# Rescheduling of weight quantisation, weight transposes and context splitting across engines in a gated cross-attention and quantised FFN block, with one PSUM bank reassignment and a longer warm-up

A Trainium2 kernel in raw Bass, reviewed for correctness before it was run.

## The reference

~~~python
import numpy as np
import jax
import jax.numpy as jnp
def _softmax(x, axis=-1):
    return jax.nn.softmax(x, axis=axis)
def _gelu(x):
    return jax.nn.gelu(x, approximate=True)
def _silu(x):
    return jax.nn.silu(x)
def _sigmoid(x):
    return jax.nn.sigmoid(x)
def _layernorm(x, axis=-1, eps=1e-05):
    m = jnp.mean(x, axis=axis, keepdims=True)
    v = jnp.var(x, axis=axis, keepdims=True)
    return (x - m) / jnp.sqrt(v + eps)
def _scatter_add(tgt, idx, src, axis=0):
    return tgt.at[idx].add(src)
def _segment_sum(src, seg, n):
    return jax.ops.segment_sum(src, seg, n)
kernel_name = 'mk_flamingo_gated_d1_seqx_r8_2db9c7'
def setup_inputs(seed: int=0):
    np.random.seed(seed)
    _w = jnp.asarray
    def _rec_inputs():
        import jax
        import jax.numpy as jnp
        _rk = jax.random.key(seed)
        x = -0.000125 + 0.9999 * jax.random.normal(jax.random.fold_in(_rk, 1), (4, 256, 256), jnp.float32)
        _lenS = 256 - jax.random.randint(jax.random.fold_in(_rk, 7), (4,), 0, max(1, 256 // 4) + 1, jnp.int32)
        _lenS2 = 512 - jax.random.randint(jax.random.fold_in(_rk, 8), (4,), 0, max(1, 512 // 4) + 1, jnp.int32)
        _ctx_2048P = jax.random.normal(jax.random.fold_in(_rk, 11), (4, 16, 256), jnp.float32)
        _ctx_2048c = jax.random.dirichlet(jax.random.fold_in(_rk, 511), 0.3 * jnp.ones((16,), jnp.float32), (4, 512))
        _ctx_2048t = jnp.einsum('bsk,bkd->bsd', _ctx_2048c, _ctx_2048P)
        _ctx_2048t = _ctx_2048t * jax.lax.rsqrt(jnp.mean(jnp.square(_ctx_2048t)) + 1e-12) * 0.953939
        ctx_2048 = -0.000514642 + 1.00011 * (_ctx_2048t + 0.3 * jax.random.normal(jax.random.fold_in(_rk, 611), (4, 512, 256), jnp.float32))
        _validS = jnp.arange(256)[None, :] < _lenS[:, None]
        _validS2 = jnp.arange(512)[None, :] < _lenS2[:, None]
        _causal = jnp.tril(jnp.ones((256, 256), dtype=bool))
        mask_BxS2_bk0 = jnp.logical_not(jnp.broadcast_to(_validS2[:, :], (4, 512)))
        _g = jax.random.normal(jax.random.fold_in(_rk, 9001), (2, 1), jnp.float32)
        _g = jnp.sign(_g) * jnp.maximum(jnp.abs(_g), 1.0) + (_g == 0) * 1.0
        g_xattn = _g[0]
        g_ffn = _g[1]
        return (x, ctx_2048, mask_BxS2_bk0, g_xattn, g_ffn)
    x, ctx_2048, mask_BxS2_bk0, g_xattn, g_ffn = _rec_inputs()
    def _L0_xattn_setup():
        import jax, jax.numpy as jnp
        import numpy as np
        key = jax.random.key(seed)
        k1, k2, k3 = jax.random.split(key, 3)
        B, S, D, M = (8, 256, 256, 128)
        hidden_states = jax.random.normal(k1, (B, S, D), dtype=jnp.float32)
        memory_tokens = jax.random.normal(k2, (B, M, D), dtype=jnp.float32)
        memory_mask = jax.random.randint(k3, (B, M), 0, 2).astype(jnp.bool_)
        return {'hidden_states': hidden_states, 'memory_tokens': memory_tokens, 'memory_mask': memory_mask}
    _L0_xattn_all = _L0_xattn_setup()
    _L0_xattn_in = {k: v for k, v in _L0_xattn_all.items() if k in ()}
    del _L0_xattn_all
    def _L0_ffn_setup():
        import jax, jax.numpy as jnp
        import numpy as np
        EPS = 1e-05
        def activation_quant(x):
            scale = 127.0 / jnp.clip(jnp.max(jnp.abs(x), axis=-1, keepdims=True), EPS, None)
            return jnp.clip(jnp.round(x * scale), -128.0, 127.0) / scale
        def weight_quant(w):
            scale = 1.0 / jnp.clip(jnp.mean(jnp.abs(w)), EPS, None)
            return jnp.clip(jnp.round(w * scale), -1.0, 1.0) / scale
        def bitlinear(x, w):
            xq = x + jax.lax.stop_gradient(activation_quant(x) - x)
            wq = w + jax.lax.stop_gradient(weight_quant(w) - w)
            return jnp.einsum('bsd,hd->bsh', xq, wq)
        key = jax.random.key(seed)
        k1, k2, k3 = jax.random.split(key, 3)
        B, S, D, H = (4, 256, 256, 1024)
        x = jax.random.normal(k1, (B, S, D), dtype=jnp.float32)
        w1 = jax.random.normal(k2, (H, D), dtype=jnp.float32) * 0.02
        w2 = jax.random.normal(k3, (D, H), dtype=jnp.float32) * 0.02
        return {'x': x, 'w1': w1, 'w2': w2}
    _L0_ffn_all = _L0_ffn_setup()
    _L0_ffn_in = {k: v for k, v in _L0_ffn_all.items() if k in ('w1', 'w2')}
    del _L0_ffn_all
    return {'x': x, 'ctx_2048': ctx_2048, 'mask_BxS2_bk0': mask_BxS2_bk0, 'g_xattn': g_xattn, 'g_ffn': g_ffn, 'L0_ffn_w1': _L0_ffn_in['w1'], 'L0_ffn_w2': _L0_ffn_in['w2']}
def reference(x, ctx_2048, mask_BxS2_bk0, g_xattn, g_ffn, L0_ffn_w1, L0_ffn_w2):
    import jax
    import jax.numpy as jnp
    def _L0_xattn_ref(hidden_states, memory_tokens, memory_mask):
        import jax, jax.numpy as jnp
        import numpy as np
        B, S, D = hidden_states.shape
        scale = 1.0 / jnp.sqrt(jnp.asarray(D, hidden_states.dtype))
        scores = jnp.einsum('bsd,bmd->bsm', hidden_states, memory_tokens) * scale
        neg_inf = jnp.asarray(-1e+30, scores.dtype)
        scores = jnp.where(memory_mask[:, None, :], scores, neg_inf)
        attn = jax.nn.softmax(scores, axis=-1)
        readout = jnp.einsum('bsm,bmd->bsd', attn, memory_tokens)
        valid_b = jnp.any(memory_mask, axis=-1)
        out = jnp.where(valid_b[:, None, None], readout, jnp.zeros_like(readout))
        return out
    def _L0_ffn_ref(x, w1, w2):
        import jax, jax.numpy as jnp
        import numpy as np
        EPS = 1e-05
        def activation_quant(x):
            scale = 127.0 / jnp.clip(jnp.max(jnp.abs(x), axis=-1, keepdims=True), EPS, None)
            return jnp.clip(jnp.round(x * scale), -128.0, 127.0) / scale
        def weight_quant(w):
            scale = 1.0 / jnp.clip(jnp.mean(jnp.abs(w)), EPS, None)
            return jnp.clip(jnp.round(w * scale), -1.0, 1.0) / scale
        def bitlinear(x, w):
            xq = x + jax.lax.stop_gradient(activation_quant(x) - x)
            wq = w + jax.lax.stop_gradient(weight_quant(w) - w)
            return jnp.einsum('bsd,hd->bsh', xq, wq)
        h = bitlinear(x, w1)
        h = jax.nn.gelu(h, approximate=False)
        return bitlinear(h, w2)
    x = x + jnp.tanh(g_xattn[0]) * _L0_xattn_ref(_layernorm(x, axis=-1), ctx_2048, mask_BxS2_bk0)
    x = x + jnp.tanh(g_ffn[0]) * _L0_ffn_ref(_layernorm(x, axis=-1), L0_ffn_w1, L0_ffn_w2)
    return x
_drawn_inputs = setup_inputs
def setup_inputs(seed=0):
    import zlib
    import numpy as np
    out = dict(_drawn_inputs(seed))
    spreads = {}
    factors = {}
    for name, (base, spread) in spreads.items():
        noise = np.random.default_rng([zlib.crc32(name.encode()), seed]).standard_normal(out[name].shape)
        drawn = base * np.exp(spread * noise) if base else spread * noise
        out[name] = jnp.asarray(drawn.astype(out[name].dtype))
    for name, factor in factors.items():
        out[name] = (out[name] * factor).astype(out[name].dtype)
    return out
~~~

## The kernel before

This version passed the check below.

~~~python
from contextlib import ExitStack
import concourse.bass as bass
from concourse import mybir
F32 = mybir.dt.float32
F32R = mybir.dt.float32r
BF16 = mybir.dt.bfloat16
F16 = mybir.dt.float16
I16 = mybir.dt.int16
ALU = mybir.AluOpType
ACT = mybir.ActivationFunctionType
AX = mybir.AxisListType
P = 128
BANK = 512
EPS = 1e-5
QMAX = 127.0
MASKED = 1e30
def gated_block(nc, x, ctx_in, mask, g_xattn, g_ffn, w1, w2, out):
    B, S, D = x.shape
    M = ctx_in.shape[1]
    H = w1.shape[0]
    RT = S // P
    NT = B * RT
    KD = D // P
    MT = M // P
    HT = H // P
    assert RT == 2 and KD == 2 and MT == 4 and M == BANK and H == 2 * BANK and HT == 8 and B == 4
    HBUF = 4
    EBUF = 4
    WARM = 8
    with ExitStack() as stack:
        def sb(name, shape, dt):
            return stack.enter_context(nc.sbuf_tensor(name, shape, dt))
        def ps(name, shape, dt):
            return stack.enter_context(nc.psum_tensor(name, shape, dt))
        def sem(name):
            return stack.enter_context(nc.semaphore(name))
        x_sb = sb("x_sb", [P, NT, D], F32)
        c_sb = sb("c_sb", [P, B, MT, D], F32)
        w1_sb = sb("w1_sb", [P, HT, D], F32)
        w2_sb = sb("w2_sb", [P, KD, H], F32)
        mask_sb = sb("mask_sb", [B, M], mask.dtype)
        ident = sb("ident", [P, P], F32)
        ident16 = sb("ident16", [P, P], F16)
        ones = sb("ones", [P, P], F32)
        batch_row = sb("batch_row", [P, B, P], BF16)
        power = sb("power", [P, RT], F32)
        mask_bias = sb("mask_bias", [P, M], BF16)
        gate_rows = sb("gate_rows", [P, 8], F32)
        valid = sb("valid", [B, 1], F32)
        gates = sb("gates", [P, 8], F32)
        tanh_g = sb("tanh_g", [P, 2], F32)
        gate_b = sb("gate_b", [P, B], F32)
        stats1 = sb("stats1", [P, NT, 6], F32)
        mv1 = sb("mv1", [P, NT, 2], F32)
        var1 = sb("var1", [P, NT], F32)
        rstd1 = sb("rstd1", [P, NT], F32)
        xs = sb("xs", [P, NT, D], F32)
        xsT = sb("xsT", [P, KD, NT * P], F32)
        cT = sb("cT", [P, B, KD, M], F32)
        c_hi = sb("c_hi", [P, B, MT, D], F32R)
        c_lo = sb("c_lo", [P, B, MT, D], F32R)
        neg_max = sb("neg_max", [P, NT], F32)
        row_sum = sb("row_sum", [P, NT], F32)
        E = sb("E", [P, EBUF, M], F32)
        ET_hi = sb("ET_hi", [P, EBUF, MT * P], F32R)
        ET_lo = sb("ET_lo", [P, EBUF, MT * P], F32R)
        inv_sum = sb("inv_sum", [P, NT], F32)
        readout_scale = sb("readout_scale", [P, NT], F32)
        x1 = sb("x1", [P, NT, D], F32)
        stats2 = sb("stats2", [P, NT, 6], F32)
        mv2 = sb("mv2", [P, NT, 2], F32)
        var2 = sb("var2", [P, NT], F32)
        rstd2 = sb("rstd2", [P, NT], F32)
        x1c = sb("x1c", [P, NT, D], F32)
        absmax1 = sb("absmax1", [P, NT], F32)
        amax1 = sb("amax1", [P, NT], F32)
        step1 = sb("step1", [P, NT], F32)
        inv_step1 = sb("inv_step1", [P, NT], F32)
        qscale1 = sb("qscale1", [P, NT], F32)
        descale1 = sb("descale1", [P, NT], F32)
        q1 = sb("q1", [P, NT, D], I16)
        q1T = sb("q1T", [P, KD, NT, P], BF16)
        w_abs = sb("w_abs", [P, 4], F32)
        w_mean = sb("w_mean", [P, 2], F32)
        w_inv = sb("w_inv", [P, 2], F32)
        k2 = sb("k2", [P, 1], F32)
        w1q = sb("w1q", [P, HT, D], I16)
        w2q = sb("w2q", [P, KD, H], I16)
        w1T = sb("w1T", [P, KD, H], BF16)
        w2T = sb("w2T", [P, HT, D], BF16)
        h = sb("h", [P, HBUF, H], F32)
        absmax2 = sb("absmax2", [P, NT], F32)
        step2 = sb("step2", [P, NT], F32)
        qscale2 = sb("qscale2", [P, NT], F32)
        descale2 = sb("descale2", [P, NT], F32)
        q2 = sb("q2", [P, HBUF, H], I16)
        q2T = sb("q2T", [P, HBUF, H], BF16)
        y = x1c
        w_junk = h[:, 0, :]
        w_halves = [[w1_sb[:, 4 * n:4 * n + 4, :].rearrange("p j d -> p (j d)") for n in range(2)],
                    [w2_sb[:, n, :] for n in range(2)]]
        warm = sb("warm", [P, BANK], BF16)
        big = ps("big", [P, 4, BANK], F32)
        tr = ps("tr", [P, 2, BANK], F32)
        po = ps("po", [P, 2, BANK], F32)
        def halves(ap):
            return ap.bitcast(I16)
        x_in = [sem(f"x_in{b}") for b in range(B)]
        c_in = [sem(f"c_in{b}") for b in range(B)]
        w_in = [sem(f"w{i + 1}_in") for i in range(2)]
        mask_in = sem("mask_in")
        g_in = sem("g_in")
        out_done = sem("out_done")
        cleared = sem("cleared")
        warm_ok = sem("warm_ok")
        ones_ok = sem("ones_ok")
        bias_cleared = sem("bias_cleared")
        gate_rows_cleared = sem("gate_rows_cleared")
        ident_ok = sem("ident_ok")
        ident16_ok = sem("ident16_ok")
        rows_ok = sem("rows_ok")
        mask_ok = sem("mask_ok")
        valid_ok = sem("valid_ok")
        gate_rows_ok = sem("gate_rows_ok")
        gates_mm = sem("gates_mm")
        gates_ok = sem("gates_ok")
        tanh_ok = sem("tanh_ok")
        gate_b_ok = sem("gate_b_ok")
        stats1_ok = sem("stats1_ok")
        mv1_ok = sem("mv1_ok")
        var1_ok = sem("var1_ok")
        rstd1_ok = sem("rstd1_ok")
        xs_ok = sem("xs_ok")
        xs_tr = sem("xs_tr")
        xsT_ok = sem("xsT_ok")
        c_tr = sem("c_tr")
        cT_ok = sem("cT_ok")
        c_hi_ok = sem("c_hi_ok")
        c_lo_ok = sem("c_lo_ok")
        scores_mm = sem("scores_mm")
        max_ok = sem("max_ok")
        exp_ok = sem("exp_ok")
        e_tr = sem("e_tr")
        ET_hi_ok = sem("ET_hi_ok")
        ET_lo_ok = sem("ET_lo_ok")
        readout_mm = sem("readout_mm")
        inv_sum_ok = sem("inv_sum_ok")
        readout_scale_ok = sem("readout_scale_ok")
        x1_ok = sem("x1_ok")
        stats2_ok = sem("stats2_ok")
        mv2_ok = sem("mv2_ok")
        var2_ok = sem("var2_ok")
        rstd2_ok = sem("rstd2_ok")
        x1c_ok = sem("x1c_ok")
        absmax1_ok = sem("absmax1_ok")
        amax1_ok = sem("amax1_ok")
        step1_ok = sem("step1_ok")
        inv_step1_ok = sem("inv_step1_ok")
        qscale1_ok = sem("qscale1_ok")
        descale1_ok = sem("descale1_ok")
        q1_ok = sem("q1_ok")
        q1_tr = sem("q1_tr")
        q1T_ok = sem("q1T_ok")
        w_abs_ok = sem("w_abs_ok")
        w_sum_mm = sem("w_sum_mm")
        w_mean_ok = sem("w_mean_ok")
        w_inv_ok = sem("w_inv_ok")
        k2_ok = sem("k2_ok")
        wq_ok = sem("wq_ok")
        w_tr = sem("w_tr")
        wT_ok = sem("wT_ok")
        hidden_mm = sem("hidden_mm")
        gelu_ok = sem("gelu_ok")
        absmax2_ok = sem("absmax2_ok")
        step2_ok = sem("step2_ok")
        qscale2_ok = sem("qscale2_ok")
        descale2_ok = sem("descale2_ok")
        q2_ok = sem("q2_ok")
        q2_tr = sem("q2_tr")
        q2T_ok = sem("q2T_ok")
        ffn_mm = sem("ffn_mm")
        y_ok = sem("y_ok")
        block = stack.enter_context(nc.Block())
        def e_bank(t):
            return tr[:, 1, :] if t % RT == 0 else big[:, 0, :]
        def q1_bank(b):
            return tr[:, 0, :] if b + 1 < B else po[:, 1, :]
        def w_bank(c):
            return tr[:, 0, :] if c == 2 else big[:, 1, :]
        def hidden_banks(t):
            return 2 * ((t + 1) % 2)
        @block.sync
        def _(sp):
            def load_x(b):
                sp.dma_start(x_sb[:, RT * b:RT * b + RT, :],
                             x[b].rearrange("(p i) d -> p i d", i=RT)).then_inc(x_in[b], 16)
            def load_c(b):
                sp.dma_start(c_sb[:, b, :, :],
                             ctx_in[b].rearrange("(p j) d -> p j d", j=MT)).then_inc(c_in[b], 16)
            load_x(0)
            load_c(0)
            sp.dma_start(mask_sb[:, :], mask).then_inc(mask_in, 16)
            load_x(1)
            load_c(1)
            sp.dma_start(w1_sb[:, :, :], w1.rearrange("(j p) d -> p j d", p=P)).then_inc(w_in[0], 16)
            load_x(2)
            load_c(2)
            sp.dma_start(w2_sb[:, :, :], w2.rearrange("(i p) n -> p i n", p=P)).then_inc(w_in[1], 16)
            load_x(3)
            load_c(3)
            for t in range(NT):
                b, i = t // RT, t % RT
                sp.wait_ge(y_ok, t + 1)
                sp.dma_start(out[b].rearrange("(p i) d -> p i d", i=RT)[:, i, :], y[:, t, :]).then_inc(out_done, 16)
            sp.wait_ge(out_done, 16 * NT)
        @block.gpsimd
        def _(pool):
            pool.memset(ident[:, :], 0.0).then_inc(cleared, 1)
            pool.wait_ge(cleared, 1)
            pool.affine_select(out=ident[:, :], in_=ident[:, :], compare_op=ALU.not_equal, fill=1.0, base=0,
                               pattern=[[-1, P]], channel_multiplier=1).then_inc(ident_ok, 1)
            pool.memset(power[:, :], -0.5)
            pool.memset(batch_row[:, :, :], 0.0).then_inc(cleared, 1)
            pool.wait_ge(cleared, 2)
            pool.affine_select(out=batch_row[:, :, :], in_=batch_row[:, :, :], compare_op=ALU.not_equal, fill=1.0,
                               base=0, pattern=[[-1, B], [0, P]], channel_multiplier=1).then_inc(rows_ok, 1)
            def ln1_rstd(b):
                t = slice(RT * b, RT * b + RT)
                pool.wait_ge(mv1_ok, RT * (b + 1))
                pool.tensor_scalar(var1[:, t], mv1[:, t, 1], EPS, float(D), ALU.add, ALU.mult).then_inc(var1_ok, 1)
                pool.wait_ge(var1_ok, b + 1)
                pool.tensor_tensor(rstd1[:, t], var1[:, t], power[:, :], ALU.pow).then_inc(rstd1_ok, 1)
            def split_c_lo(b):
                pool.wait_ge(c_hi_ok, b + 1)
                pool.tensor_tensor(c_lo[:, b, :, :], c_sb[:, b, :, :], c_hi[:, b, :, :].bitcast(F32),
                                   ALU.subtract).then_inc(c_lo_ok, 1)
            def quant1_scales(b):
                t = slice(RT * b, RT * b + RT)
                pool.wait_ge(mv2_ok, RT * (b + 1))
                pool.tensor_scalar(var2[:, t], mv2[:, t, 1], EPS, 1.0, ALU.add, ALU.mult).then_inc(var2_ok, 1)
                pool.wait_ge(var2_ok, b + 1)
                pool.tensor_tensor(rstd2[:, t], var2[:, t], power[:, :], ALU.pow).then_inc(rstd2_ok, 1)
                pool.wait_ge(rstd2_ok, b + 1)
                pool.wait_ge(absmax1_ok, b + 1)
                pool.tensor_tensor(amax1[:, t], absmax1[:, t], rstd2[:, t], ALU.mult).then_inc(amax1_ok, 1)
                pool.wait_ge(amax1_ok, b + 1)
                pool.tensor_scalar(step1[:, t], amax1[:, t], EPS, 1.0 / QMAX, ALU.max, ALU.mult)\
                    .then_inc(step1_ok, 1)
                pool.wait_ge(inv_step1_ok, b + 1)
                pool.tensor_tensor(qscale1[:, t], inv_step1[:, t], rstd2[:, t], ALU.mult).then_inc(qscale1_ok, 1)
            def descale_rows1(b):
                t = slice(RT * b, RT * b + RT)
                pool.wait_ge(step1_ok, b + 1)
                pool.wait_ge(w_mean_ok, 1)
                pool.tensor_scalar(descale1[:, t], step1[:, t], w_mean[:, 0:1], 1.0, ALU.mult, ALU.mult)\
                    .then_inc(descale1_ok, 1)
            ln1_rstd(0)
            pool.wait_ge(mask_in, 16)
            pool.wait_ge(bias_cleared, 1)
            pool.tensor_scalar(mask_bias[0:B, :].rearrange("b (j p) -> b j p", j=MT),
                               mask_sb[:, :].rearrange("b (p j) -> b j p", j=MT),
                               MASKED, -MASKED, ALU.mult, ALU.add).then_inc(mask_ok, 1)
            ln1_rstd(1)
            split_c_lo(0)
            ln1_rstd(2)
            split_c_lo(1)
            quant1_scales(0)
            descale_rows1(0)
            ln1_rstd(3)
            split_c_lo(2)
            quant1_scales(1)
            descale_rows1(1)
            split_c_lo(3)
            quant1_scales(2)
            descale_rows1(2)
            pool.wait_ge(k2_ok, 1)
            for t in range(NT):
                if t == 3:
                    quant1_scales(3)
                    descale_rows1(3)
                pool.wait_ge(step2_ok, t + 1)
                pool.tensor_scalar(descale2[:, t:t + 1], step2[:, t:t + 1], k2[:, :], 1.0, ALU.mult, ALU.mult)\
                    .then_inc(descale2_ok, 1)
        @block.scalar
        def _(act):
            def copy_xsT(b):
                act.wait_ge(xs_tr, b + 1)
                act.activation(xsT[:, :, RT * P * b:RT * P * (b + 1)],
                               tr[:, 0, :].rearrange("p (k r) -> p k r", k=KD), ACT.Copy).then_inc(xsT_ok, 1)
            def copy_cT(b, k):
                act.wait_ge(c_tr, KD * b + k + 1)
                act.activation(cT[:, b, k, :], big[:, 2 + k, :], ACT.Copy).then_inc(cT_ok, 1)
            def split_c_hi(b):
                act.wait_ge(c_in[b], 16)
                act.activation(c_hi[:, b, :, :], c_sb[:, b, :, :], ACT.Copy).then_inc(c_hi_ok, 1)
            def exp(t):
                act.wait_ge(max_ok, t + 1)
                if t >= EBUF:
                    act.wait_ge(e_tr, t - EBUF + 1)
                act.activation(E[:, t % EBUF, :], big[:, t % RT, :], ACT.Exp, bias=neg_max[:, t:t + 1],
                               accum_out=row_sum[:, t:t + 1]).then_inc(exp_ok, 1)
            def split_ET_hi(t):
                act.wait_ge(e_tr, t + 1)
                if t >= EBUF:
                    act.wait_ge(readout_mm, t - EBUF + 1)
                act.activation(ET_hi[:, t % EBUF, :], e_bank(t), ACT.Copy).then_inc(ET_hi_ok, 1)
            def weight_abs(i, half):
                n = 2 * i + half
                act.wait_ge(w_in[i], 16)
                if n > 0:
                    act.wait_ge(w_abs_ok, n)
                act.activation(w_junk, w_halves[i][half], ACT.Abs, accum_out=w_abs[:, n:n + 1])\
                    .then_inc(w_abs_ok, 1)
            def copy_q1T(b):
                act.wait_ge(q1_tr, b + 1)
                act.activation(q1T[:, :, RT * b:RT * b + RT, :],
                               halves(q1_bank(b))[:, 0:RT * KD * P].rearrange(
                                   "p (k i r) -> p k i r", k=KD, i=RT), ACT.Copy).then_inc(q1T_ok, 1)
            def gelu(t):
                act.wait_ge(hidden_mm, t + 1)
                act.wait_ge(descale1_ok, t // RT + 1)
                if t >= HBUF:
                    act.wait_ge(q2_ok, t - HBUF + 1)
                n = hidden_banks(t)
                act.activation(h[:, t % HBUF, :], big[:, n:n + 2, :].rearrange("p a n -> p (a n)"), ACT.Gelu,
                               scale=descale1[:, t:t + 1]).then_inc(gelu_ok, 1)
            def copy_q2T(t):
                act.wait_ge(q2_tr, t + 1)
                if t >= HBUF:
                    act.wait_ge(ffn_mm, t - HBUF + 1)
                act.activation(q2T[:, t % HBUF, :], halves(tr[:, (t + 1) % 2, :]), ACT.Copy).then_inc(q2T_ok, 1)
            act.wait_ge(gate_rows_cleared, 1)
            act.dma_start(gate_rows[0:1, B:B + 1], g_xattn.rearrange("(a n) -> a n", a=1)).then_inc(g_in, 16)
            act.dma_start(gate_rows[0:1, B + 1:B + 2], g_ffn.rearrange("(a n) -> a n", a=1)).then_inc(g_in, 16)
            copy_cT(0, 0)
            copy_cT(0, 1)
            copy_xsT(0)
            split_c_hi(0)
            for b in range(B):
                if b >= 2:
                    copy_q1T(b - 2)
                exp(RT * b)
                if b + 1 < B:
                    split_c_hi(b + 1)
                exp(RT * b + 1)
                if b == 0:
                    act.wait_ge(gates_ok, 1)
                    act.activation(tanh_g[:, :], gates[:, B:B + 2], ACT.Tanh).then_inc(tanh_ok, 1)
                split_ET_hi(RT * b)
                split_ET_hi(RT * b + 1)
                if b + 1 < B:
                    copy_xsT(b + 1)
                    copy_cT(b + 1, 0)
                    copy_cT(b + 1, 1)
                if b < 2:
                    weight_abs(b, 0)
                    weight_abs(b, 1)
            gelu(0)
            copy_q1T(B - 2)
            for t in range(1, NT):
                gelu(t)
                if t == 5:
                    copy_q1T(B - 1)
                if t >= 2:
                    copy_q2T(t - 2)
            copy_q2T(NT - 2)
            copy_q2T(NT - 1)
        @block.vector
        def _(dve):
            def ln1_stats(b):
                dve.wait_ge(x_in[b], 16)
                for t in range(RT * b, RT * b + RT):
                    dve.bn_stats(stats1[:, t, :], x_sb[:, t, :]).then_inc(stats1_ok, 1)
                for t in range(RT * b, RT * b + RT):
                    dve.wait_ge(stats1_ok, t + 1)
                    dve.bn_aggr(mv1[:, t, :], stats1[:, t, :]).then_inc(mv1_ok, 1)
            def normalise(b):
                dve.wait_ge(rstd1_ok, b + 1)
                for t in range(RT * b, RT * b + RT):
                    dve.tensor_scalar(xs[:, t, :], x_sb[:, t, :], mv1[:, t, 0:1], rstd1[:, t:t + 1],
                                      ALU.subtract, ALU.mult).then_inc(xs_ok, 1)
            def row_max(t):
                dve.wait_ge(scores_mm, t + 1)
                dve.tensor_reduce(neg_max[:, t:t + 1], big[:, t % RT, :], AX.X, ALU.max, negate=True)\
                    .then_inc(max_ok, 1)
            def split_ET_lo(t):
                dve.wait_ge(ET_hi_ok, t + 1)
                dve.tensor_tensor(ET_lo[:, t % EBUF, :], e_bank(t), ET_hi[:, t % EBUF, :].bitcast(F32),
                                  ALU.subtract).then_inc(ET_lo_ok, 1)
            def readout_scales(b):
                t = slice(RT * b, RT * b + RT)
                dve.wait_ge(exp_ok, RT * (b + 1))
                dve.reciprocal(inv_sum[:, t], row_sum[:, t]).then_inc(inv_sum_ok, 1)
                dve.wait_ge(inv_sum_ok, b + 1)
                dve.tensor_scalar(readout_scale[:, t], inv_sum[:, t], gate_b[:, b:b + 1], None, ALU.mult)\
                    .then_inc(readout_scale_ok, 1)
            def add_readout(t):
                dve.wait_ge(readout_mm, t + 1)
                if t % RT == 0:
                    dve.wait_ge(readout_scale_ok, t // RT + 1)
                dve.scalar_tensor_tensor(x1[:, t, :], po[:, t % 2, 0:D], readout_scale[:, t:t + 1], x_sb[:, t, :],
                                         ALU.mult, ALU.add).then_inc(x1_ok, 1)
            def ln2_stats(b):
                tiles = range(RT * b, RT * b + RT)
                for t in tiles:
                    dve.wait_ge(x1_ok, t + 1)
                    dve.bn_stats(stats2[:, t, :], x1[:, t, :]).then_inc(stats2_ok, 1)
                for t in tiles:
                    dve.wait_ge(stats2_ok, t + 1)
                    dve.bn_aggr(mv2[:, t, :], stats2[:, t, :]).then_inc(mv2_ok, 1)
                for t in tiles:
                    dve.wait_ge(mv2_ok, t + 1)
                    dve.tensor_scalar(x1c[:, t, :], x1[:, t, :], mv2[:, t, 0:1], None, ALU.subtract)\
                        .then_inc(x1c_ok, 1)
                dve.wait_ge(x1c_ok, RT * (b + 1))
                dve.tensor_reduce(absmax1[:, RT * b:RT * b + RT], x1c[:, RT * b:RT * b + RT, :], AX.X, ALU.max,
                                  apply_absolute_value=True).then_inc(absmax1_ok, 1)
            def invert_step1(b):
                t = slice(RT * b, RT * b + RT)
                dve.wait_ge(step1_ok, b + 1)
                dve.reciprocal(inv_step1[:, t], step1[:, t]).then_inc(inv_step1_ok, 1)
            def quant1(b):
                dve.wait_ge(qscale1_ok, b + 1)
                for t in range(RT * b, RT * b + RT):
                    dve.tensor_scalar(q1[:, t, :], x1c[:, t, :], qscale1[:, t:t + 1], QMAX, ALU.mult, ALU.min)\
                        .then_inc(q1_ok, 1)
            def weight_mean(i):
                dve.wait_ge(w_sum_mm, i + 1)
                dve.tensor_scalar(w_mean[:, i:i + 1], tr[:, 1, 0:1], 1.0 / (H * D), EPS, ALU.mult, ALU.max)\
                    .then_inc(w_mean_ok, 1)
                dve.wait_ge(w_mean_ok, i + 1)
                dve.reciprocal(w_inv[:, i:i + 1], w_mean[:, i:i + 1]).then_inc(w_inv_ok, 1)
            def quant_weight(i, wq, w):
                dve.wait_ge(w_inv_ok, i + 1)
                dve.tensor_scalar(wq[:, :, :], w[:, :, :], w_inv[:, i:i + 1], 1.0, ALU.mult, ALU.min)\
                    .then_inc(wq_ok, 1)
            def copy_wT(c):
                dve.wait_ge(w_tr, c + 1)
                src = halves(w_bank(c))
                if c < 2:
                    dst = w1T[:, :, 4 * P * c:4 * P * (c + 1)]
                    src = src.rearrange("p (k n) -> p k n", k=KD)
                else:
                    dst = w2T[:, :, P * (c - 2):P * (c - 1)]
                    src = src.rearrange("p (j n) -> p j n", j=HT)
                dve.tensor_scalar(dst, src, -1.0, None, ALU.max).then_inc(wT_ok, 1)
            def hidden_absmax(t):
                dve.wait_ge(gelu_ok, t + 1)
                dve.tensor_reduce(absmax2[:, t:t + 1], h[:, t % HBUF, :], AX.X, ALU.max,
                                  apply_absolute_value=True).then_inc(absmax2_ok, 1)
                dve.wait_ge(absmax2_ok, t + 1)
                dve.tensor_scalar(step2[:, t:t + 1], absmax2[:, t:t + 1], EPS, 1.0 / QMAX, ALU.max, ALU.mult)\
                    .then_inc(step2_ok, 1)
                dve.wait_ge(step2_ok, t + 1)
                dve.reciprocal(qscale2[:, t:t + 1], step2[:, t:t + 1]).then_inc(qscale2_ok, 1)
            def quant2(t):
                dve.wait_ge(qscale2_ok, t + 1)
                if t >= HBUF:
                    dve.wait_ge(q2_tr, t - HBUF + 1)
                dve.tensor_scalar(q2[:, t % HBUF, :], h[:, t % HBUF, :], qscale2[:, t:t + 1], QMAX,
                                  ALU.mult, ALU.min).then_inc(q2_ok, 1)
            def add_ffn(t):
                dve.wait_ge(ffn_mm, t + 1)
                dve.wait_ge(descale2_ok, t + 1)
                dve.scalar_tensor_tensor(y[:, t, :], po[:, t % 2, 0:D], descale2[:, t:t + 1], x1[:, t, :],
                                         ALU.mult, ALU.add).then_inc(y_ok, 1)
            dve.memset(warm[:, :], 0.0).then_inc(warm_ok, 1)
            dve.memset(gate_rows[:, :], 0.0).then_inc(gate_rows_cleared, 1)
            dve.memset(mask_bias[:, :], 0.0).then_inc(bias_cleared, 1)
            dve.memset(ones[:, :], 1.0).then_inc(ones_ok, 1)
            ln1_stats(0)
            dve.wait_ge(ident_ok, 1)
            dve.tensor_copy(ident16[:, :], ident[:, :]).then_inc(ident16_ok, 1)
            normalise(0)
            ln1_stats(1)
            dve.wait_ge(mask_in, 16)
            dve.tensor_reduce(valid[:, :], mask_sb[:, :], AX.X, ALU.max).then_inc(valid_ok, 1)
            dve.wait_ge(valid_ok, 1)
            dve.wait_ge(gate_rows_cleared, 1)
            dve.tensor_scalar(gate_rows[0:B, 0:B], ident[0:B, 0:B], valid[:, :], None, ALU.mult)\
                .then_inc(gate_rows_ok, 1)
            normalise(1)
            for b in range(B):
                if b >= 1:
                    ln2_stats(b - 1)
                row_max(RT * b)
                if b + 2 < B:
                    ln1_stats(b + 2)
                if 1 <= b < 3:
                    weight_mean(b - 1)
                row_max(RT * b + 1)
                if b == 0:
                    dve.wait_ge(gates_mm, 1)
                    dve.tensor_copy(gates[:, :], tr[:, 1, 0:8]).then_inc(gates_ok, 1)
                if b == 1:
                    quant_weight(0, w1q, w1_sb)
                if b == 2:
                    quant_weight(1, w2q, w2_sb)
                    dve.tensor_tensor(k2[:, :], w_mean[:, 1:2], tanh_g[:, 1:2], ALU.mult).then_inc(k2_ok, 1)
                if b >= 1:
                    invert_step1(b - 1)
                if b + 2 < B:
                    normalise(b + 2)
                if b == 0:
                    dve.wait_ge(tanh_ok, 1)
                    dve.tensor_scalar(gate_b[:, :], gates[:, 0:B], tanh_g[:, 0:1], None, ALU.mult)\
                        .then_inc(gate_b_ok, 1)
                    dve.wait_ge(gate_b_ok, 1)
                readout_scales(b)
                split_ET_lo(RT * b)
                if b >= 1:
                    quant1(b - 1)
                split_ET_lo(RT * b + 1)
                if 1 <= b < B - 1:
                    copy_wT(b - 1)
                if b == B - 1:
                    copy_wT(2)
                    copy_wT(3)
                add_readout(RT * b)
                add_readout(RT * b + 1)
            for t in range(NT + 2):
                if t < NT:
                    hidden_absmax(t)
                    quant2(t)
                if t == 1:
                    ln2_stats(B - 1)
                if t == 2:
                    invert_step1(B - 1)
                    quant1(B - 1)
                if t >= 2:
                    add_ffn(t - 2)
        @block.tensor
        def _(pe):
            def transpose_xs(b):
                for k in range(KD):
                    for i in range(RT):
                        t = RT * b + i
                        pe.wait_ge(xs_ok, t + 1)
                        last = pe.transpose(tr[:, 0, (k * RT + i) * P:(k * RT + i + 1) * P],
                                            xs[:, t, k * P:(k + 1) * P], ident[:, :])
                last.then_inc(xs_tr, 1)
            def transpose_ctx(b):
                pe.wait_ge(c_in[b], 16)
                if b >= 1:
                    pe.wait_ge(cT_ok, KD * b)
                for k in range(KD):
                    for j in range(MT):
                        last = pe.transpose(big[:, 2 + k, j * P:(j + 1) * P], c_sb[:, b, j, k * P:(k + 1) * P],
                                            ident[:, :])
                    last.then_inc(c_tr, 1)
            def scores(t):
                b = t // RT
                pe.wait_ge(xsT_ok, b + 1)
                if t % RT == 0 and t >= RT:
                    pe.wait_ge(ET_lo_ok, t)
                if t % RT == 1 and 2 <= b:
                    pe.wait_ge(wT_ok, b - 1)
                elif t % RT == 1 and b == 1:
                    pe.wait_ge(exp_ok, t - 1)
                pe.matmul(big[:, t % RT, :], batch_row[:, b, :], mask_bias[:, :], start=True, stop=False)
                for k in range(KD):
                    pe.wait_ge(cT_ok, KD * b + k + 1)
                    last = pe.matmul(big[:, t % RT, :], xsT[:, k, t * P:(t + 1) * P], cT[:, b, k, :],
                                     start=False, stop=(k == KD - 1))
                last.then_inc(scores_mm, 1)
            def transpose_E(t):
                pe.wait_ge(exp_ok, t + 1)
                for j in range(MT):
                    last = pe.transpose(e_bank(t)[:, j * P:(j + 1) * P], E[:, t % EBUF, j * P:(j + 1) * P],
                                        ident[:, :])
                last.then_inc(e_tr, 1)
            def readout(t):
                b, e = t // RT, t % EBUF
                pe.wait_ge(ET_hi_ok, t + 1)
                if t % RT == 0:
                    pe.wait_ge(c_hi_ok, b + 1)
                    pe.wait_ge(c_lo_ok, b + 1)
                if t >= 2:
                    pe.wait_ge(x1_ok, t - 1)
                dst = po[:, t % 2, 0:D]
                for j in range(MT):
                    pe.matmul(dst, ET_hi[:, e, j * P:(j + 1) * P], c_hi[:, b, j, :], start=(j == 0), stop=False)
                    pe.matmul(dst, ET_hi[:, e, j * P:(j + 1) * P], c_lo[:, b, j, :], start=False, stop=False)
                pe.wait_ge(ET_lo_ok, t + 1)
                for j in range(MT):
                    last = pe.matmul(dst, ET_lo[:, e, j * P:(j + 1) * P], c_hi[:, b, j, :], start=False,
                                     stop=(j == MT - 1))
                last.then_inc(readout_mm, 1)
            def transpose_q1(b):
                pe.wait_ge(q1_ok, RT * (b + 1))
                dst = q1_bank(b).bitcast(F16)
                for k in range(KD):
                    for i in range(RT):
                        last = pe.transpose(dst[:, (k * RT + i) * P:(k * RT + i + 1) * P],
                                            q1[:, RT * b + i, k * P:(k + 1) * P].bitcast(F16), ident16[:, :])
                last.then_inc(q1_tr, 1)
            def transpose_w(c):
                pe.wait_ge(wq_ok, 1 if c < 2 else 2)
                dst = w_bank(c).bitcast(F16)
                n = 0
                for k in range(KD if c < 2 else 1):
                    for j in range(4 if c < 2 else HT):
                        src = w1q[:, 4 * c + j, k * P:(k + 1) * P] if c < 2 else w2q[:, c - 2, j * P:(j + 1) * P]
                        last = pe.transpose(dst[:, n * P:(n + 1) * P], src.bitcast(F16), ident16[:, :])
                        n += 1
                last.then_inc(w_tr, 1)
            def sum_weight_abs(i):
                pe.wait_ge(w_abs_ok, 2 * (i + 1))
                pe.wait_ge(ET_lo_ok, RT * i + 1)
                for half in range(2):
                    last = pe.matmul(tr[:, 1, 0:1], ones[:, :], w_abs[:, 2 * i + half:2 * i + half + 1],
                                     start=(half == 0), stop=(half == 1))
                last.then_inc(w_sum_mm, 1)
            def hidden(t):
                b, bank = t // RT, hidden_banks(t)
                pe.wait_ge(q1T_ok, b + 1)
                if t >= 2:
                    pe.wait_ge(gelu_ok, t - 1)
                for k in range(KD):
                    for n in range(2):
                        last = pe.matmul(big[:, bank + n, :], q1T[:, k, t, :],
                                         w1T[:, k, n * BANK:(n + 1) * BANK], start=(k == 0), stop=(k == KD - 1))
                last.then_inc(hidden_mm, 1)
            def transpose_q2(t):
                pe.wait_ge(q2_ok, t + 1)
                if t >= 2:
                    pe.wait_ge(q2T_ok, t - 1)
                dst = tr[:, (t + 1) % 2, :].bitcast(F16)
                for j in range(HT):
                    last = pe.transpose(dst[:, j * P:(j + 1) * P], q2[:, t % HBUF, j * P:(j + 1) * P].bitcast(F16),
                                        ident16[:, :])
                last.then_inc(q2_tr, 1)
            def ffn_out(t):
                pe.wait_ge(q2T_ok, t + 1)
                if t >= 2:
                    pe.wait_ge(y_ok, t - 1)
                for j in range(HT):
                    last = pe.matmul(po[:, t % 2, 0:D], q2T[:, t % HBUF, j * P:(j + 1) * P], w2T[:, j, :],
                                     start=(j == 0), stop=(j == HT - 1))
                last.then_inc(ffn_mm, 1)
            pe.wait_ge(warm_ok, 1)
            for _ in range(WARM):
                pe.matmul(po[:, 1, :], warm[:, 0:P], warm[:, :], start=True, stop=True)
            pe.wait_ge(ident_ok, 1)
            transpose_ctx(0)
            transpose_xs(0)
            pe.wait_ge(rows_ok, 1)
            pe.wait_ge(mask_ok, 1)
            pe.wait_ge(ident16_ok, 1)
            for b in range(B):
                scores(RT * b)
                scores(RT * b + 1)
                if b == 0:
                    pe.wait_ge(gate_rows_ok, 1)
                    pe.wait_ge(g_in, 32)
                    pe.wait_ge(ones_ok, 1)
                    pe.matmul(tr[:, 1, 0:8], ones[:, :], gate_rows[:, :], start=True, stop=True)\
                        .then_inc(gates_mm, 1)
                    pe.wait_ge(xsT_ok, 1)
                if b >= 2:
                    pe.wait_ge(q1T_ok, b - 1)
                if b + 1 < B:
                    transpose_xs(b + 1)
                    transpose_ctx(b + 1)
                else:
                    pe.wait_ge(wT_ok, 2)
                    hidden(0)
                    transpose_w(2)
                if b == 0:
                    pe.wait_ge(gates_ok, 1)
                elif b < 3:
                    pe.wait_ge(w_mean_ok, b)
                transpose_E(RT * b)
                transpose_E(RT * b + 1)
                if b >= 1:
                    transpose_w(b - 1 if b + 1 < B else 3)
                readout(RT * b)
                readout(RT * b + 1)
                if b < 2:
                    sum_weight_abs(b)
                if b >= 1:
                    if b + 1 < B:
                        pe.wait_ge(xsT_ok, b + 2)
                    else:
                        pe.wait_ge(wT_ok, 4)
                    transpose_q1(b - 1)
            pe.wait_ge(ET_lo_ok, NT)
            hidden(1)
            hidden(2)
            for t in range(NT):
                if t == 1:
                    pe.wait_ge(q1T_ok, B - 1)
                transpose_q2(t)
                if t + 3 < NT:
                    if t == 3:
                        pe.wait_ge(y_ok, 2)
                        transpose_q1(B - 1)
                    hidden(t + 3)
                if t == 0:
                    pe.wait_ge(x1_ok, NT)
                if t >= 1:
                    ffn_out(t - 1)
            ffn_out(NT - 1)
_INS = ['x', 'ctx_2048', 'mask_BxS2_bk0', 'g_xattn', 'g_ffn', 'L0_ffn_w1', 'L0_ffn_w2']
_OUTS = [((4, 256, 256), 'float32')]
def kernel(**inputs):
    import numpy as _np
    import concourse.bacc as _bacc
    from concourse import mybir as _mybir
    from concourse.bass_utils import run_bass_kernel_spmd as _run
    nc = _bacc.Bacc("TRN2", target_bir_lowering=False, num_devices=1)
    arrays, args = {}, []
    for name in _INS:
        a = _np.ascontiguousarray(inputs[name])
        arrays[f"in_{name}_dram"] = a
        args.append(nc.dram_tensor(f"in_{name}_dram", a.shape, _mybir.dt.from_np(a.dtype), kind="ExternalInput").ap())
    for i, (shape, dtype) in enumerate(_OUTS):
        dt = _mybir.dt.from_np(_np.dtype(dtype))
        args.append(nc.dram_tensor(f"out_{i}_dram", shape, dt, kind="ExternalOutput").ap())
    gated_block(nc, *args)
    r = _run(nc, [arrays], core_ids=[0])
    got = tuple(r.results[0][f"out_{i}_dram"] for i in range(len(_OUTS)))
    return got[0]
~~~

## The change

The change shortens the attention phase by moving work off the critical path of each batch. Weight absolute sums are spread between the two exponentials, and the weight-sum matmuls run after the next batch's scores. Weight quantisation follows the `split_ET_lo` calls, and the transposes of chunks 0, 1 and 3 follow the readout, with the DVE copying chunks 0 and 1 at the start of the next batch. The fourth weight transpose moves to the second `tr` bank so that both `big` score banks are free for `hidden(1)`, and three more warm-up matmuls keep the PE clock up.

~~~diff
--- before.py
+++ after.py
@@ -25,9 +25,9 @@
     HT = H // P
     assert RT == 2 and KD == 2 and MT == 4 and M == BANK and H == 2 * BANK and HT == 8 and B == 4
     HBUF = 4
     EBUF = 4
-    WARM = 8
+    WARM = 11
     with ExitStack() as stack:
         def sb(name, shape, dt):
             return stack.enter_context(nc.sbuf_tensor(name, shape, dt))
         def ps(name, shape, dt):
@@ -185,9 +185,9 @@
             return tr[:, 1, :] if t % RT == 0 else big[:, 0, :]
         def q1_bank(b):
             return tr[:, 0, :] if b + 1 < B else po[:, 1, :]
         def w_bank(c):
-            return tr[:, 0, :] if c == 2 else big[:, 1, :]
+            return (big[:, 1, :], big[:, 1, :], tr[:, 0, :], tr[:, 1, :])[c]
         def hidden_banks(t):
             return 2 * ((t + 1) % 2)
         @block.sync
         def _(sp):
@@ -339,10 +339,10 @@
             for b in range(B):
                 if b >= 2:
                     copy_q1T(b - 2)
                 exp(RT * b)
-                if b + 1 < B:
-                    split_c_hi(b + 1)
+                if b < 2:
+                    weight_abs(b, 0)
                 exp(RT * b + 1)
                 if b == 0:
                     act.wait_ge(gates_ok, 1)
                     act.activation(tanh_g[:, :], gates[:, B:B + 2], ACT.Tanh).then_inc(tanh_ok, 1)
@@ -351,10 +351,10 @@
                 if b + 1 < B:
                     copy_xsT(b + 1)
                     copy_cT(b + 1, 0)
                     copy_cT(b + 1, 1)
+                    split_c_hi(b + 1)
                 if b < 2:
-                    weight_abs(b, 0)
                     weight_abs(b, 1)
             gelu(0)
             copy_q1T(B - 2)
             for t in range(1, NT):
@@ -480,45 +480,45 @@
             dve.tensor_scalar(gate_rows[0:B, 0:B], ident[0:B, 0:B], valid[:, :], None, ALU.mult)\
                 .then_inc(gate_rows_ok, 1)
             normalise(1)
             for b in range(B):
+                if b >= 2:
+                    copy_wT(b - 2)
                 if b >= 1:
                     ln2_stats(b - 1)
                 row_max(RT * b)
                 if b + 2 < B:
                     ln1_stats(b + 2)
-                if 1 <= b < 3:
-                    weight_mean(b - 1)
                 row_max(RT * b + 1)
                 if b == 0:
                     dve.wait_ge(gates_mm, 1)
                     dve.tensor_copy(gates[:, :], tr[:, 1, 0:8]).then_inc(gates_ok, 1)
-                if b == 1:
-                    quant_weight(0, w1q, w1_sb)
-                if b == 2:
-                    quant_weight(1, w2q, w2_sb)
-                    dve.tensor_tensor(k2[:, :], w_mean[:, 1:2], tanh_g[:, 1:2], ALU.mult).then_inc(k2_ok, 1)
+                if 1 <= b < 3:
+                    weight_mean(b - 1)
                 if b >= 1:
                     invert_step1(b - 1)
-                if b + 2 < B:
-                    normalise(b + 2)
+                if b == B - 1:
+                    copy_wT(2)
                 if b == 0:
                     dve.wait_ge(tanh_ok, 1)
                     dve.tensor_scalar(gate_b[:, :], gates[:, 0:B], tanh_g[:, 0:1], None, ALU.mult)\
                         .then_inc(gate_b_ok, 1)
                     dve.wait_ge(gate_b_ok, 1)
                 readout_scales(b)
                 split_ET_lo(RT * b)
+                split_ET_lo(RT * b + 1)
                 if b >= 1:
                     quant1(b - 1)
-                split_ET_lo(RT * b + 1)
-                if 1 <= b < B - 1:
-                    copy_wT(b - 1)
-                if b == B - 1:
-                    copy_wT(2)
-                    copy_wT(3)
+                if b + 2 < B:
+                    normalise(b + 2)
+                if b == 1:
+                    quant_weight(0, w1q, w1_sb)
+                if b == 2:
+                    quant_weight(1, w2q, w2_sb)
+                    dve.tensor_tensor(k2[:, :], w_mean[:, 1:2], tanh_g[:, 1:2], ALU.mult).then_inc(k2_ok, 1)
                 add_readout(RT * b)
                 add_readout(RT * b + 1)
+            copy_wT(3)
             for t in range(NT + 2):
                 if t < NT:
                     hidden_absmax(t)
                     quant2(t)
@@ -552,9 +552,9 @@
                 b = t // RT
                 pe.wait_ge(xsT_ok, b + 1)
                 if t % RT == 0 and t >= RT:
                     pe.wait_ge(ET_lo_ok, t)
-                if t % RT == 1 and 2 <= b:
+                if t % RT == 1 and b >= 2:
                     pe.wait_ge(wT_ok, b - 1)
                 elif t % RT == 1 and b == 1:
                     pe.wait_ge(exp_ok, t - 1)
                 pe.matmul(big[:, t % RT, :], batch_row[:, b, :], mask_bias[:, :], start=True, stop=False)
@@ -656,8 +656,10 @@
                     pe.wait_ge(ones_ok, 1)
                     pe.matmul(tr[:, 1, 0:8], ones[:, :], gate_rows[:, :], start=True, stop=True)\
                         .then_inc(gates_mm, 1)
                     pe.wait_ge(xsT_ok, 1)
+                if 1 <= b < 3:
+                    sum_weight_abs(b - 1)
                 if b >= 2:
                     pe.wait_ge(q1T_ok, b - 1)
                 if b + 1 < B:
                     transpose_xs(b + 1)
@@ -671,23 +673,21 @@
                 elif b < 3:
                     pe.wait_ge(w_mean_ok, b)
                 transpose_E(RT * b)
                 transpose_E(RT * b + 1)
-                if b >= 1:
-                    transpose_w(b - 1 if b + 1 < B else 3)
                 readout(RT * b)
                 readout(RT * b + 1)
-                if b < 2:
-                    sum_weight_abs(b)
                 if b >= 1:
                     if b + 1 < B:
                         pe.wait_ge(xsT_ok, b + 2)
                     else:
-                        pe.wait_ge(wT_ok, 4)
+                        pe.wait_ge(wT_ok, 3)
                     transpose_q1(b - 1)
+                    transpose_w(b - 1 if b + 1 < B else 3)
             pe.wait_ge(ET_lo_ok, NT)
             hidden(1)
             hidden(2)
+            pe.wait_ge(wT_ok, 4)
             for t in range(NT):
                 if t == 1:
                     pe.wait_ge(q1T_ok, B - 1)
                 transpose_q2(t)
~~~

## The check

The check is the build for the chip, then a run in the instruction-level simulator with its race detector on. The run must end, and the outputs must be finite and agree with the reference within bounds. The ways it can end:

A. it passes
B. a data race: two accesses to the same memory (SBUF, PSUM or DRAM) that nothing orders, a PSUM bank conflict among them
C. a semaphore race: a wait that different increments can meet, or an increment or clear that is not ordered with a wait and can change what the wait sees
D. deadlock or hang: instructions wait on each other for ever, whether the build finds the cycle, the simulator stops, or the run times out
E. NaN or inf turns up in an output or on the way
F. wrong values: finite, but they differ from the reference by more than the check allows
G. a read of memory that was never written or still holds another tile's data, or an access out of bounds
H. the build refuses the kernel: no space, an operand or instruction that the hardware rules do not allow, or a check of the builder such as low-precision accumulation
I. the chip stops the program with an error

## The review, before the run

The moved work touches three shared PSUM banks and several monotonic semaphores, so bank ownership comes first. The Trainium skill's PSUM page asks for engines to be ordered per bank and quadrant, not per address, so whole banks are traced.

**`tr[:, 1]`** carries gates, weight sums, even E tiles, w chunk 3, then q2.
- `sum_weight_abs(b-1)` now runs in batch b and waits `ET_lo_ok >= 2(b-1)+1`, so the previous even E tile has been read by ACT and DVE.
- `transpose_E(2b)` then waits `w_mean_ok >= b` for b = 1 and 2. For b = 3, `scores(6)` has already waited `ET_lo_ok >= 6`.
- `transpose_w(3)` follows `readout(6)`, which waits `ET_lo_ok >= 7`, the last read of E tile 6.
- `transpose_q2(0)` writes the bank after the new `pe.wait_ge(wT_ok, 4)`, which also covers `w2T` for `ffn_out`. Safe.

**`big[:, 1]`**: `transpose_w(0)` and `transpose_w(1)` come after `transpose_E(3)` and `transpose_E(5)`, which wait `exp_ok` 4 and 6, so scores 3 and 5 are consumed. `scores(5)` and `scores(7)` wait `wT_ok` 1 and 2, supplied by `copy_wT(b - 2)` at the top of the DVE's batch. `hidden(1)` needs only `exp_ok >= 8`, already waited in `transpose_E(7)`, because chunk 3 no longer uses this bank.

**`tr[:, 0]`**: the order is xs0, xs1, xs2, q1(0), xs3, q1(1), w2, q1(2), q2(1). Between them stand `xsT_ok` 1, 2, 3, `q1T_ok` 1, `xsT_ok` 4, `q1T_ok` 2, `wT_ok` 3 and `q1T_ok` 3. The lowered wait `pe.wait_ge(wT_ok, 3)` is exactly `copy_wT(2)`, the only chunk in this bank.

**`big[:, 0]`, `big[:, 2:4]` and `po`**: `ET_lo_ok >= 8` frees bank 0 for `hidden(1)`. `cT_ok >= 8` in `scores(6)` frees banks 2 and 3 for `hidden(0)`. In `po`, `x1_ok` guards each reuse by a readout, and the extra warm-up writes are PE writes before `readout(1)`.

**Counts.** PE issues chunks 0, 1, 2, 3 and DVE copies them in that order, so `w_tr` and `wT_ok` both run 1 to 4. ACT issues `weight_abs` as (0,0), (0,1), (1,0), (1,1), matching `w_abs_ok` n. Each compute semaphore keeps one incrementing engine.

**Cycles.** The most suspect waits are these.
- `copy_wT(0)` blocks the DVE at batch 2 on `w_tr` 1. PE reaches it after `q1_ok` 2 and `wq_ok` 1, both issued in DVE batch 1, and after `xsT_ok` 3, issued at the end of ACT batch 1. It needs nothing from batch 2.
- `copy_wT(1)` at batch 3 is the same one batch later, with `xsT_ok` 4.
- `copy_wT(2)` sits before `split_ET_lo(6)`. PE issues `transpose_w(2)` before any batch 3 E transpose and needs only `q1T_ok` 2, `wT_ok` 2 and `wq_ok` 2.
- `sum_weight_abs(1)` needs `w_abs_ok` 4 from ACT batch 1, which depends on `c_tr` 6 from PE batch 1.
- Pool's `split_c_lo(1)` waits the later `c_hi_ok` 2, but `ln1_rstd(2)` precedes it, so `normalise(2)` is not blocked. `normalise(3)` needs `ln1_rstd(3)` behind `quant1_scales(0)` and `descale_rows1(0)`; `inv_step1_ok` 1 and `w_mean_ok` 1 come earlier in DVE batch 1.

**SBUF.** `w_junk` aliases `h[:, 0, :]`. Its writes are chained by `w_abs_ok`, and `gelu(0)` waits `hidden_mm` 1, which follows the PE wait for `w_abs_ok` 4. `k2` reads `w_mean` after the wait in `weight_mean(1)`. `q1`, `xs`, `c_hi` and `cT` have a slice per tile or batch. `ET_hi` reuse waits `readout_mm`.

**Shapes and numerics.** Chunk 3 fills 8 × 128 half-words, one 2 KiB bank, as before. No operand, dtype or summation order changes.

The least trusted place is the `tr[:, 1]` handover from E tile 6 through w chunk 3 to q2(0); the waits above close it.

Chances: A 93%, B 2.5%, C 0.5%, D 2%, E 0.3%, F 0.8%, G 0.4%, H 0.4%, I 0.1%.

Forecast: A.

## The result

The version passed the check.

## Which parts matter

Each of these was run through the same check:

- the change without its part at lines 495 to 521 (from `if b == 1:`) of the kernel before: deadlocked ("DeadlockException: Deadlock detected! / simulate(): machine quiescent with 23 timeline(s) still parked — deadlock: /   core 0 I-122: parked on SemWait { wait: SyncWait { sync_type: semaphore, id: 157, ant_name: Some("inv_step1_ok"), wait_mode: sem_ge_imm, wait_value: Some(1), wait_reg: None }, receive_overhead_ns: 35 }")
- the change without its part at lines 675 to 690 (from `if b >= 1:`) of the kernel before: failed with a data race ("PsumBankConflict: PSUM bank conflict (core 0): DVE READ(tr) and the earlier PE WRITE(tr) both use PSUM bank 5, partitions 0-31, and nothing orders them: the earlier instruction is PE instruction #84 and engine DVE is only synchronized with PE instructions through #82. Two engines may not access one 2048-byte PSUM bank within the same 32-partition quadrant at the same time, reads included and whether or not their bytes overlap (here partitions 0-127 on PE and 0-127 on DVE): the bank is one single-ported RAM per partition and the hardware does not arbitrat")

## Why

The change moves the same weight work to other points on several engines, so it holds only if every move is complete on both sides and every shared bank still changes hands behind a wait.

**The weight sum in `tr[:, 1]`.** `sum_weight_abs(i)` must run once per weight. With the change it runs only at the new place, `if 1 <= b < 3:` `sum_weight_abs(b - 1)`, after waiting `ET_lo_ok` for the last even E tile. `weight_mean(i)` reads the bank after `dve.wait_ge(w_sum_mm, i + 1)`, and PE waits `w_mean_ok` before `transpose_E(RT * b)` overwrites the bank.

The run without the part at lines 675 to 690 keeps the old call too. `w_sum_mm` then reaches 1 from the first `sum_weight_abs(0)`, and a second one follows in the next batch.

Counting PE matmuls and transposes from one gives 11 warm-up, 8 and 4 first transposes, 6 scores, 1 gate matmul, 12 transposes, 8 E transposes, 24 readout matmuls, 2 sums and 6 scores, which is 82. The second sum is #83 and #84.

That matches the message. DVE is synchronised through #82, which fits `row_max(3)` waiting `scores_mm` 4, while #84 wrote bank 5, which is `tr[:, 1]`. The reader that follows `row_max(3)` is `weight_mean(0)`. The instruction names come from this count; the message gives only numbers.

**`weight_mean` on the DVE.** Its old call, before `row_max(RT * b + 1)`, is deleted, and the new call lies in the part at lines 495 to 521. Without that part, read literally, neither call exists.

In that variant's DVE order, `quant_weight(0, w1q, w1_sb)` stands before `invert_step1(0)` in batch 1. It waits `w_inv_ok` 1, which only `weight_mean` increments. `invert_step1(0)` is never reached, so Pool stays in `quant1_scales(0)` on `inv_step1_ok` 1, the wait printed. The other parked waits are not printed.

**Chunk 3 in `tr[:, 1]`.** E tile 6 uses this bank. Formerly `transpose_w(3)` stood before `readout(6)`, which was safe while its bank was `big[:, 1]`. It now follows both readouts, whose `pe.wait_ge(ET_lo_ok, t + 1)` shows that E tile 6 has been read. With the new bank and the old place, the weight transposes could overwrite E tile 6 before DVE read it. The second partial run contains this arrangement but stops earlier, so the hazard itself was not run.

**The wait before `transpose_q1(2)`.** It fell from `wT_ok` 4 to 3. In PE order the wait now precedes `transpose_w(3)`, and `copy_wT(3)` waits `w_tr` 4 from that transpose. Keeping 4 would make PE wait for a copy that needs PE's own later work (not run). The value 3 is enough, since chunk 2 is what must leave `tr[:, 0]`.

**`copy_wT` at the head of a batch.** DVE reaches `copy_wT(0)` after `quant1(0)` and `quant_weight(0, ...)` of batch 1. PE needs both before it issues `transpose_w(0)`, which stands after `transpose_q1(0)`. Placing that copy before `quant1(0)` would close a cycle (not run). `scores(5)` and `scores(7)` wait `wT_ok` 1 and 2 before they rewrite `big[:, 1]`.

The pass shows that the arrangement as a whole meets this check. It does not test each wait alone: whether the new `pe.wait_ge(wT_ok, 4)` is needed was not run, nor was `WARM = 8` with the rest of the change. No timing is printed, so any speed gain is unsettled.

## On a chip

The Trainium skill's PSUM page says that the hardware does not arbitrate a bank collision but reports an error and may return wrong data, so the bank orders traced here matter on a chip as well. Whether ScalarE's table error or fp32-to-int16 rounding on a chip would move values across a quantisation step, and whether 11 warm-up matmuls help, is left open; nothing shown settles either.

## The review in hindsight

The forecast was right. What decided it was tracing `tr[:, 1]` whole, from weight sum to E tile to chunk 3 to q2, and matching `pe.wait_ge(wT_ok, 3)` to `copy_wT(2)`. The dependency walk for `copy_wT(0)` ruled out one possible cycle.

There is one real gap. The paragraph on counts covers `w_tr`, `wT_ok` and `w_abs_ok`, then says "Each compute semaphore keeps one incrementing engine." That says nothing about how many increments there are, and `w_sum_mm`, `w_mean_ok` and `w_inv_ok` are not counted. Both partial runs come down to that chain: one issues `sum_weight_abs(0)` twice, the other never issues `weight_mean`. Counting the diff's removed and added calls would have closed it: each is removed once and added once, for two trips.

The place named as least trusted, E tile 6 to chunk 3 to q2(0), is in the right bank, but the run that failed on that bank points to the earlier weight-sum handover.

## What to carry to other kernels

When a call moves between places in a hand-synchronised kernel, count the removed and added calls on each engine: the partial runs here show that a call left in both places can satisfy its wait too early, and a call left in neither can stop the engines. A monotonic wait such as `w_sum_mm >= 1` does not hold back a later write to that bank; check what keeps such a write from running beside the read. When a buffer changes bank, trace every tenant of the new bank in code order again, because the Trainium skill's PSUM page asks for ordering by bank and quadrant, not by address.
